# A change to a kernel

A Trainium2 kernel in raw Bass. Each change is traced through the code before it is run; then its result is given, and at the end why.

## The inputs

From the reference program:

~~~python
kernel_name = 'mk_conv_attn_hybrid_d2_conv_nhwc128_e7f0a8'
~~~

The reference program's inputs, by name, type and shape:

~~~text
x: float32 [4, 64, 64, 128]
L0_conv_w_qkv: float32 [128, 384]
L0_conv_w_out: float32 [128, 128]
L0_conv_b_out: float32 [128]
L1_attn_W_qkv: float32 [384, 128]
L1_attn_W_out: float32 [128, 128]
L1_attn_b_out: float32 [128]
L1_attn_gn_w: float32 [128]
L1_attn_gn_b: float32 [128]
L1_ffn_router_w: float32 [128, 8]
L1_ffn_router_b: float32 [8]
L1_ffn_expert_w: float32 [8, 128, 128]
L1_ffn_expert_b: float32 [8, 128]
~~~

## The kernel

This version passes the check below. Parts that the changes do not touch are left out, as marked.

~~~python
import numpy as np
import concourse.bass as bass
from concourse import mybir
from contextlib import ExitStack
F32 = mybir.dt.float32
F32R = mybir.dt.float32r
U32 = mybir.dt.uint32
I32 = mybir.dt.int32
ALU = mybir.AluOpType
ACT = mybir.ActivationFunctionType
X_AX = mybir.AxisListType.X
P = 128
B = 4
N = 64 * 64
C = 128
T = N // P
H = 4
D = C // H
CH = 512
NCH = N // CH
TPB = CH // P
G = 32
EXPERTS = 8
SCALE0 = 10.0
SCALE1 = D ** -0.5
SAFE_BOUND = 40.0
MAGIC = 0x5F3759DF
STEPS = 2 * T
SCORED = STEPS * NCH
LEAD = 1
HEADS = (range(LEAD), range(LEAD, H))
PART = (slice(0, LEAD * CH), slice(LEAD * CH, H * CH))
RING = 6
HEAD = 12
LAG = 5
def aside(jt):
    return jt % 4 == 1
ASIDE = T // 4
ADDED = [jt for jt in range(T) if not aside(jt) and jt > 3]
ADDS = 2 * (2 + len(ADDED))
ADDS0 = 14
DADDS = ASIDE - 1
MERGE0 = 2
FREE0 = 2
NORMALISED = 8
GEN = STEPS * (NCH + 1)
def bank(tile, h):
    return 7 if h < LEAD else tile % 2 * 3 + h - LEAD
def freed_by(tile, p):
    return 2 * tile - 2 if p == 0 else 2 * tile - 3
def slot(jt):
    return (jt - (jt + 2) // 4) % RING
def valued_after(jt, first):
    if first:
        return [jt - LAG] if jt >= LAG else []
    if jt < LAG:
        return [jt - LAG]
    return [] if jt == LAG else [0] if jt == LAG + 1 else [1, 2] if jt == LAG + 2 else [jt - LAG]
def held_before(jt):
    return max(w for w in range(jt - 12, jt) if not aside(w % T) and slot(w % T) == slot(jt))
def adds_until(j):
    if j < 0:
        return adds_until(T + j) - ADDS
    return 2 if j in (0, 2) else 4 if j in (1, 3) else 2 * (3 + ADDED.index(j))
HALF = T // 2
HCH = NCH // 2
NDVE = EXPERTS // 2
EBUF = 3
PRE_LINKS = 31
MIX_LINKS = 141
def hybrid_kernel(nc, x, w_qkv0, w_out0, b_out0, w_qkvT, w_outT, b_out1, gn_w, gn_b, router_w, router_b,
# ... lines 72 to 75 left out
    with ctx:
        def sb(name, shape, dt=F32, stack=ctx):
            return stack.enter_context(nc.sbuf_tensor(name, shape, dt))
        def sem(name):
            return ctx.enter_context(nc.semaphore(name))
        def settle(engine):
            engine.sem_inc(s_settled, 1)
        X = sb("X", [P, T, C])
        XT = sb("XT", [P, N])
        Q = sb("Q", [P, N])
        K = sb("K", [P, N])
        V = sb("V", [P, T, C])
        KE = sb("KE", [P, 3 * N])
        EA = sb("EA", [P, 2, H * CH])
        RM = sb("RM", [P, H, CH])
        XN = sb("XN", [P, T, C])
        E = KE[:, :].rearrange("p (r n) -> p r n", r=RING)
        SQ = KE[:, 0:2 * N].rearrange("p (m n) -> p m n", m=2)
        KT, QE, Z = KE[:, 0:N], KE[:, N:2 * N], KE[:, 2 * N:3 * N]
        QT = EA[:, :, :].rearrange("p k n -> p (k n)")
        ACC = XT[:, :].rearrange("p (g n) -> p g n", g=2)
        DACC = RM[:, :, :].rearrange("p h n -> p (h n)")
        ZX = RM[:, :, :].rearrange("p (k t) n -> p k t n", k=2)
        WQKV = sb("WQKV", [P, 3 * C])
        WOUT0 = sb("WOUT0", [P, C])
        WR = sb("WR", [P, EXPERTS])
        RB = sb("RB", [P, EXPERTS])
        BO0 = sb("BO0", [P, C])
        BO1 = sb("BO1", [P, C])
        GNW = sb("GNW", [P, C])
        GNB = sb("GNB", [P, C])
        EB = sb("EB", [P, TPB, C])
        WEXP = sb("WEXP", [P, EXPERTS, C])
        WQKV1 = sb("WQKV1", [P, 3 * C])
        WOUT1 = sb("WOUT1", [P, C])
        CONST = sb("CONST", [P, 6 * P])
        IDENT = CONST[:, 0:P]
        GAVG = CONST[:, P:2 * P]
        ONES = CONST[:, 2 * P:3 * P]
        NEG = CONST[:, 3 * P:4 * P]
        BLOCK = CONST[:, 4 * P:5 * P]
        RANK = CONST[:, 5 * P:5 * P + EXPERTS]
        ST = sb("ST", [P, T, 6])
        MV = sb("MV", [P, 2])
        SMALL = sb("SMALL", [P, 16])
        KSUM = sb("KSUM", [P, 2])
        SS = sb("SS", [P, 2, NCH])
        MXS = sb("MXS", [P, NCH])
        RT = sb("RT", [P, T])
        RU = sb("RU", [P, T])
        RA = sb("RA", [P, T])
        RY = sb("RY", [P, T])
        MEAN = sb("MEAN", [P, T])
        FLAG = sb("FLAG", [P, 1], I32)
        NIL = sb("NIL", [P, 2, 2])
        PVC = sb("PVC", [P, CH])
        REC = sb("REC", [P, CH])
        SMC = sb("SMC", [P, CH])
        Z2 = sb("Z2", [P, 2, 2 * C])
        NM = sb("NM", [P, T])
        QM = sb("QM", [P, T * H])
        QSUM = sb("QSUM", [P, T * H])
        CTX = sb("CTX", [P, C])
        AT = sb("AT", [P, C])
        AT2 = sb("AT2", [P, C])
        GA = sb("GA", [P, C])
        GB = sb("GB", [P, C])
        L = sb("L", [P, T, EXPERTS])
        PR = sb("PR", [P, T, EXPERTS])
        OH = sb("OH", [P, T, EXPERTS])
        TK = sb("TK", [P, T, EXPERTS])
        GT = sb("GT", [P, T, EXPERTS])
        G32 = sb("G32", [P, T, 32])
        GTT = sb("GTT", [P, NCH, P])
        R1 = sb("R1", [P, 4, T])
        BK8 = ctx.enter_context(nc.psum_tensor("BK8", [P, 8, CH], F32))
        BK = [BK8[:, i, :] for i in range(8)]
        PV, SM = BK[6], BK[7]
# ... lines 154 to 197 left out
        s_mix = sem("s_mix")
        s_x0 = sem("s_x0")
        s_x1 = sem("s_x1")
        s_ln = sem("s_ln")
        s_z_d = sem("s_z_d")
# ... lines 203 to 223 left out
        s_y1 = sem("s_y1")
        s_y2 = sem("s_y2")
        s_bst = sem("s_bst")
        s_gst = sem("s_gst")
        s_route = sem("s_route")
        s_rt = sem("s_rt")
        s_rte = sem("s_rte")
# ... lines 231 to 239 left out
        COMB = T * NDVE
        PAIRS = T // 2 * 3
        def expert_bank(t, part):
            return BK[1 + 2 * (t % EBUF) + part]
        def exps(jt, p):
            return EA[:, jt // 4 % 2, PART[p]] if aside(jt) else E[:, slot(jt), PART[p]]
        def head_exps(jt, h):
            columns = slice(h * CH, (h + 1) * CH)
            return EA[:, jt // 4 % 2, columns] if aside(jt) else E[:, slot(jt), columns]
        def scored(tile, p):
            first = bank(tile, HEADS[p][0])
            return BK8[:, first:first + len(HEADS[p]), :]
        k_order = (*range(HCH, NCH), *range(HCH))
        q_order = (*range(1, NCH), 0)
# ... lines 254 to 267 left out
            def load_x(b):
                for i in range(4):
                    part = slice(i * T // 4 * C, (i + 1) * T // 4 * C)
                    sp.dma_start(XN[:, :, :].rearrange("p t c -> p (t c)")[:, part], x_v[b, :, part]).then_inc(s_x_in[i], 16)
            def store(b):
                for i in range(4):
                    part = slice(i * T // 4 * C, (i + 1) * T // 4 * C)
                    sp.wait_ge(s_zs, b * PAIRS + (i + 1) * PAIRS // 4)
                    sp.dma_start(out_v[b, :, part], X[:, :, :].rearrange("p t c -> p (t c)")[:, part]).then_inc(s_x_out[i], 16)
# ... lines 277 to 306 left out
                def normalise(c):
                    after = b * NCH + c + 1
                    pool.wait_ge(s_rec, after + 1)
                    pool.wait_ge(s_pvc, after + 1)
                    nc.gpsimd.tensor_tensor(Q[:, c * CH:(c + 1) * CH], PVC[:, :], REC[:, :], ALU.mult).then_inc(s_ot, 1)
                def maxima(c):
                    pool.wait_ge(s_gmax, b * GEN + c * STEPS + (STEPS + 1))
                    settle(pool)
                    rm = RM[:, :, :].rearrange("p h n -> p (h n)")
                    nc.gpsimd.partition_all_reduce(rm, rm, P, bass.bass_isa.ReduceOp.max).then_inc(s_gred, 1)
                def accumulate(c, k):
                    chunk = b * NCH + c
                    jt = 4 * k + 1
                    for p in range(2):
                        pool.wait_ge(s_exp, chunk * STEPS + (2 * jt + p + 1))
                        settle(pool)
                        if k == 1:
                            pool.wait_ge(s_adds, chunk * ADDS + (ADDS0 + adds_until(1)))
                            settle(pool)
                        nc.gpsimd.dma_start(DACC[:, PART[p]], EA[:, k % 2, PART[p]], accum_op=ALU.add).then_inc(s_dacc[p], 16)
                    freed(c, k)
                def freed(c, k):
                    for p in range(2):
                        pool.wait_ge(s_dacc[p], (b * NCH + c) * (16 * DADDS) + 16 * k)
                    settle(pool)
                    pool.sem_inc(s_free, 1)
                def added(c, k):
                    pool.wait_ge(s_gadd, (b * NCH + c) * (2 * ASIDE) + 2 * (k + 1))
                    settle(pool)
                    for p in range(2):
                        nc.gpsimd.dma_start(NIL[:, 0, p:p + 1], NIL[:, 1, p:p + 1], accum_op=ALU.add).then_inc(s_dacc[p], 16)
                    freed(c, k)
# ... lines 339 to 375 left out
        def _(act):
            act.sem_inc(s_pvc, 1)
            with act.Fori(0, batches) as b:
# ... lines 379 to 403 left out
                def copy_out(after):
                    act.wait_ge(s_pv, after * T + HEAD)
                    act.wait_ge(s_ot, after)
                    nc.scalar.activation(PVC[:, :], PV, ACT.Copy).then_inc(s_pvc, 1)
# ... lines 408 to 417 left out
                            before = jt - 8 if aside(jt) else held_before(jt)
                            act.wait_ge(s_pv, chunk * T + (HEAD + before + 1))
                            if aside(jt) and jt != 9:
                                act.wait_ge(s_free, chunk * DADDS + (FREE0 + jt // 4 - 2 + (jt < 8)))
                            else:
                                act.wait_ge(s_adds, chunk * ADDS + (ADDS0 + adds_until(before)))
                        act.wait_ge(s_scores, b * SCORED + c * STEPS + (s + 1))
                        nc.scalar.activation(exps(jt, p), scored(c * T + jt, p).rearrange("p a n -> p (a n)"), ACT.Exp,
                                             scale=SCALE0).then_inc(s_exp, 1)
                for c in range(NCH):
                    exponentials(c)
                copy_out(b * NCH + NCH)
                def transposed(done, c):
                    act.wait_ge(s_zT, b * (2 * NCH) + done * NCH + c + 1)
                    nc.scalar.activation(XT[:, c * CH:(c + 1) * CH], BK[c], ACT.Copy).then_inc(s_zc, 1)
                def normed(half):
                    act.wait_ge(s_ln, b * 2 + half + 1)
                    chunks = range(half * HCH, (half + 1) * HCH)
                    for c in chunks[1::2]:
                        for t in range(c * TPB, (c + 1) * TPB):
                            last = nc.scalar.activation(Z[:, t * C:(t + 1) * C], X[:, t, :], ACT.Identity,
                                                        bias=NM[:, t:t + 1], scale=RY[:, t:t + 1])
                        last.then_inc(s_z_a, 1)
                    for c in chunks:
                        transposed(0, c)
                def keys(c):
                    act.wait_ge(s_k1, b * NCH + c + 1)
                    nc.scalar.activation(K[:, c * CH:(c + 1) * CH], BK[c], ACT.Copy).then_inc(s_k1c, 1)
                def values1(c):
                    act.wait_ge(s_v1, b * NCH + c + 1)
                    nc.scalar.activation(V[:, c * TPB:(c + 1) * TPB, :].rearrange("p t c -> p (t c)"), BK[c],
                                         ACT.Copy).then_inc(s_v1c, 1)
                for half in range(2):
                    chunks = range(half * HCH, (half + 1) * HCH)
                    normed(half)
                    for c in chunks:
                        keys(c)
                    if half == 0:
                        for c in chunks:
                            values1(c)
                def q_exponentials(chunks):
                    for c in chunks:
                        act.wait_ge(s_q1s, b * NCH + c + 1)
                        nc.scalar.activation(QE[:, c * CH:(c + 1) * CH], QE[:, c * CH:(c + 1) * CH],
                                             ACT.Exp).then_inc(s_q1e, 1)
                q_exponentials(range(HCH // 2))
                act.wait_ge(s_k1x, b + 1)
                for half in (1, 0):
                    kh = K[:, half * HALF * P:(half + 1) * HALF * P]
                    nc.scalar.activation(kh, kh, ACT.Exp, bias=SMALL[:, 8:9],
                                         accum_out=KSUM[:, half:half + 1]).then_inc(s_k1e, 1)
                for c in range(HCH, NCH):
                    values1(c)
                q_exponentials(range(HCH // 2, HCH))
                for i, c in enumerate(k_order):
                    act.wait_ge(s_kT, b * NCH + i + 1)
                    nc.scalar.activation(KT[:, c * CH:(c + 1) * CH], BK[c], ACT.Copy).then_inc(s_kTc, 1)
                q_exponentials(range(HCH, NCH))
                for i, c in enumerate(q_order):
                    act.wait_ge(s_qT, b * NCH + i + 1)
                    nc.scalar.activation(QT[:, c * CH:(c + 1) * CH], BK[c], ACT.Copy).then_inc(s_qTc, 1)
                for c in range(NCH):
                    transposed(1, c)
                for half in range(2):
                    pr = PR[:, half * HALF:(half + 1) * HALF, :]
                    act.wait_ge(s_rt, b * 2 + half + 1)
                    nc.scalar.activation(pr, pr, ACT.Exp).then_inc(s_rte, 1)
                for t in range(T):
                    if t % HALF == 0:
                        act.wait_ge(s_gate, b * 2 + t // HALF + 1)
                    if t % 2 == 0 and t >= 4:
                        act.wait_ge(s_zs, b * PAIRS + 3 * (t // 2 - 2) + 1)
                    act.wait_ge(s_ex, b * T + t + 1)
                    for e in range(NDVE, EXPERTS):
                        k = slice((e - NDVE) * C, (e - NDVE + 1) * C)
                        last = nc.scalar.activation(ZX[:, t // 2 % 2, t % 2, k], expert_bank(t, 1)[:, k], ACT.Copy,
                                                    scale=GT[:, t, e:e + 1])
                    last.then_inc(s_zx, 1)
        @block.vector
        def _(dve):
            v = nc.vector
            def chain(done, before):
                n = [0]
                def link(instruction):
                    n[0] += 1
                    instruction.then_inc(done, 1)
                    dve.wait_ge(done, before + n[0])
                return link, n
            def rsqrt(link, y, a, n):
                t, u = RT[:, 0:n], RU[:, 0:n]
                link(v.tensor_scalar(t.bitcast(U32), a.bitcast(U32), 1, None, ALU.logical_shift_right))
                link(v.tensor_scalar(y.bitcast(I32), t.bitcast(I32), -1.0, float(MAGIC), ALU.mult, ALU.add))
                for _ in range(3):
                    link(v.tensor_tensor(u, y, y, ALU.mult))
                    link(v.scalar_tensor_tensor(u, u, -0.5, a, ALU.mult, ALU.mult))
                    link(v.scalar_tensor_tensor(y, u, 1.5, y, ALU.add, ALU.mult))
            def statistics(c):
                for t in range(c * TPB, (c + 1) * TPB):
                    last = v.bn_stats(ST[:, t, :], X[:, t, :])
                return last
            def deviations(mix_link, half, last):
                mix_link(last)
                tiles = slice(half * HALF, (half + 1) * HALF)
                me, qe, mo, qo = (ST[:, tiles, i] for i in (1, 2, 4, 5))
                ra, rt, ru = RA[:, 0:HALF], RT[:, 0:HALF], RU[:, 0:HALF]
                v.tensor_tensor(ru, qe, qo, ALU.add)
                mix_link(v.tensor_tensor(ra, me, mo, ALU.subtract))
                v.tensor_scalar(ru, ru, 1.0 / C, 1e-5, ALU.mult, ALU.add)
                mix_link(v.tensor_tensor(rt, ra, ra, ALU.mult))
                mix_link(v.scalar_tensor_tensor(ra, rt, 0.25, ru, ALU.mult, ALU.add))
                rsqrt(mix_link, RY[:, tiles], ra, HALF)
            def layernorm(mix_link, half, last):
                mix_link(last)
                tiles = slice(half * HALF, (half + 1) * HALF)
                me, qe, mo, qo = (ST[:, tiles, i] for i in (1, 2, 4, 5))
                mean, ra, rt, ru = MEAN[:, tiles], RA[:, 0:HALF], RT[:, 0:HALF], RU[:, 0:HALF]
                v.tensor_tensor(mean, me, mo, ALU.add)
                v.tensor_tensor(ru, qe, qo, ALU.add)
                mix_link(v.tensor_tensor(ra, me, mo, ALU.subtract))
                v.tensor_scalar(mean, mean, 0.5, None, ALU.mult)
                v.tensor_scalar(ru, ru, 1.0 / C, 1e-5, ALU.mult, ALU.add)
                mix_link(v.tensor_tensor(rt, ra, ra, ALU.mult))
                mix_link(v.scalar_tensor_tensor(ra, rt, 0.25, ru, ALU.mult, ALU.add))
                rsqrt(mix_link, RY[:, tiles], ra, HALF)
                v.scalar_tensor_tensor(NM[:, tiles], mean, -1.0, RY[:, tiles], ALU.mult, ALU.mult).then_inc(s_ln, 1)
                for c in range(half * HCH, (half + 1) * HCH, 2):
                    for t in range(c * TPB, (c + 1) * TPB):
                        last = v.tensor_scalar(Z[:, t * C:(t + 1) * C], X[:, t, :], MEAN[:, t:t + 1], RY[:, t:t + 1],
                                               ALU.subtract, ALU.mult)
                    last.then_inc(s_z_d, 1)
            dve.sem_inc(s_adds, ADDS0)
            dve.sem_inc(s_merge, MERGE0)
            dve.sem_inc(s_rec, 1)
            dve.sem_inc(s_gmax, 1)
            dve.wait_ge(s_const, 12 * 16)
            dve.wait_ge(s_cmean, 1)
            for i in range(2):
                w = WEXP[:, i * NDVE:(i + 1) * NDVE, :].rearrange("p e c -> p (e c)")
                v.tensor_tensor(w, BK[i], w, ALU.add)
            v.tensor_tensor(WR[:, :], BK[2][:, 0:EXPERTS], WR[:, :], ALU.add).then_inc(s_centred, 1)
            with dve.Fori(0, batches) as b:
                pre_link, pre_n = chain(s_pre, b * PRE_LINKS)
                for c in (*range(1, NCH), 0):
                    if c:
                        dve.wait_ge(s_xT, b * NCH + c + 1)
                    else:
                        dve.wait_ge(s_raw0, b + 1)
                    last = v.bn_stats(ST[:, c, :], BK[c])
                pre_link(last)
                settle(dve)
                v.bn_aggr(MV[:, :], ST[:, 0:NCH, :].rearrange("p a s -> p (a s)")).then_inc(s_cst, 1)
                dve.wait_ge(s_gm, b * 3 + 1)
                pre_link(v.tensor_copy(SMALL[:, 0:1], BK[0][:, 0:1]))
                pre_link(v.tensor_tensor(SMALL[:, 1:2], MV[:, 0:1], SMALL[:, 0:1], ALU.subtract))
                v.scalar_tensor_tensor(SMALL[:, 2:3], SMALL[:, 1:2], SMALL[:, 1:2], MV[:, 1:2],
                                       ALU.mult, ALU.add).then_inc(s_cst, 1)
                dve.wait_ge(s_gm, b * 3 + 2)
                pre_link(v.tensor_scalar(RA[:, 0:1], BK[0][:, 1:2], 1e-5, None, ALU.add))
                rsqrt(pre_link, SMALL[:, 3:4], RA[:, 0:1], 1)
                v.scalar_tensor_tensor(SMALL[:, 4:5], SMALL[:, 0:1], -1.0, SMALL[:, 3:4],
                                       ALU.mult, ALU.mult).then_inc(s_gn, 1)
                for c in range(0, NCH, 2):
                    v.tensor_scalar(XT[:, c * CH:(c + 1) * CH], XT[:, 0:CH] if c == 0 else BK[c],
                                    SMALL[:, 0:1], SMALL[:, 3:4], ALU.subtract, ALU.mult).then_inc(s_xn_dve, 1)
                def q_maximum(c):
                    dve.wait_ge(s_sq, b * NCH + c + 1)
                    return v.reduce_max(MXS[:, c:c + 1], SQ[:, 1, c * CH:(c + 1) * CH], X_AX)
                for c in range(NCH):
                    dve.wait_ge(s_proj, b * (3 * NCH) + c + 1)
                    v.tensor_copy(K[:, c * CH:(c + 1) * CH], BK[c]).then_inc(s_copied, 1)
                for c in range(NCH):
                    if c % 2 == 0:
                        dve.wait_ge(s_proj, b * (3 * NCH) + NCH + c + 1)
                        v.tensor_copy(Q[:, c * CH:(c + 1) * CH], BK[c]).then_inc(s_copied, 1)
                    if c:
                        q_maximum(c - 1)
                pre_link(q_maximum(NCH - 1))
                v.reduce_max(RA[:, 2:3], MXS[:, :], X_AX)
                pre_link(v.reduce_sum(RA[:, 0:2], SS[:, :, :], X_AX))
                pre_link(v.tensor_scalar(RA[:, 0:3], RA[:, 0:3], 1e-24, None, ALU.max))
                rsqrt(pre_link, SMALL[:, 6:9], RA[:, 0:3], 3)
                v.tensor_tensor(SMALL[:, 9:10], SMALL[:, 6:7], SMALL[:, 7:8], ALU.mult)
                pre_link(v.tensor_tensor(SMALL[:, 10:11], SMALL[:, 7:8], SMALL[:, 8:9], ALU.mult))
                v.tensor_tensor(SMALL[:, 14:15], SMALL[:, 10:11], RA[:, 2:3], ALU.mult).then_inc(s_bound, 1)
                first, others = slice(0, CH), slice(CH, N)
                v.tensor_scalar(Q[:, first], Q[:, first], SMALL[:, 9:10], None, ALU.mult).then_inc(s_qs, 1)
                dve.wait_ge(s_gm, b * 3 + 3)
                pre_link(v.reduce_max(SMALL[0:1, 15:16], BK[7][0:1, 0:H], X_AX))
                v.tensor_scalar(FLAG[0:1, :], SMALL[0:1, 15:16], SCALE1 * safe_bound / SCALE0, None,
                                ALU.is_gt).then_inc(s_flag, 1)
                dve.wait_ge(s_qh, b * (NCH // 2) + NCH // 2)
                v.tensor_scalar(Q[:, others], Q[:, others], SMALL[:, 9:10], None, ALU.mult).then_inc(s_qs, 1)
                dve.wait_ge(s_flag, b + 1)
                dve.wait_ge(s_bias, b * 4 + 1)
                assert pre_n[0] == PRE_LINKS, pre_n
                def maxima(first):
                    for s in range(STEPS):
                        jt, p = s // 2, s % 2
                        dve.wait_ge(s_gscore, first + (s + 1))
                        rm = RM[:, HEADS[p][0]:HEADS[p][-1] + 1, :]
                        if jt == 0:
                            v.tensor_copy(rm, scored(0, p)).then_inc(s_gmax, 1)
                        else:
                            dve.wait_ge(s_gmax, first + s)
                            v.tensor_tensor(rm, scored(0, p), rm, ALU.max).then_inc(s_gmax, 1)
                def merge(chunk, par, safe):
                    if not safe:
                        dve.wait_ge(s_adds, chunk * ADDS + ADDS0)
                        dve.sem_inc(s_merge, 2)
                        return
                    dve.wait_ge(s_free, chunk * DADDS + FREE0)
                    for p in range(2):
                        acc = ACC[:, par, PART[p]]
                        dve.wait_ge(s_adds, chunk * ADDS + (ADDS0 + p - 1))
                        v.tensor_tensor(acc, acc, DACC[:, PART[p]], ALU.add).then_inc(s_merge, 1)
                def reciprocals(after, ready, row_sums):
                    dve.wait_ge(ready, after)
                    dve.wait_ge(s_ot, after)
                    v.reciprocal(REC[:, :], row_sums).then_inc(s_rec, 1)
                def attend(c, safe):
                    chunk, par = b * NCH + c, c % 2
                    def before(work):
                        if c:
                            work()
                    def direct(jt):
                        for p in range(2):
                            acc = ACC[:, par, PART[p]]
                            dve.wait_ge(s_exp, chunk * STEPS + 2 * jt + p + 1)
                            dve.wait_ge(s_adds, chunk * ADDS + (ADDS0 + adds_until(jt - 1) + p - 1))
                            v.tensor_tensor(acc, acc, exps(jt, p), ALU.add).then_inc(s_gadd, 1)
# ... lines 648 to 672 left out
                                dve.wait_ge(s_gadd, chunk * (2 * ASIDE) + 2 * (jt // 4) + p + 1)
                            dve.wait_ge(s_adds, chunk * ADDS + (ADDS0 + 2 * (2 + i) + p - 1))
                            v.tensor_tensor(acc, acc, exps(jt, p), ALU.add).then_inc(s_adds, 1)
                    if not safe and c + 1 < NCH:
                        maxima(b * GEN + c * STEPS + STEPS)
                settle(dve)
                general = dve.value_load(FLAG[0:1, 0:1], min_val=0, max_val=1)
                with dve.If(general):
                    maxima(b * GEN)
                    for c in range(NCH):
                        attend(c, False)
                    dve.sem_inc(s_gmax, STEPS)
                    dve.wait_ge(s_scores, b * SCORED + SCORED)
                    v.memset(DACC, 0.0).then_inc(s_zero, 1)
                with dve.Else():
                    dve.sem_inc(s_zero, 1)
                    dve.sem_inc(s_gmax, GEN)
                    dve.sem_inc(s_gadd, NCH * 2 * ASIDE)
                    for c in range(NCH):
                        attend(c, True)
                mix_link, mix_n = chain(s_mix, b * MIX_LINKS)
                dve.wait_ge(s_bias, b * 4 + 4)
                def onto_x(ready, done, c):
                    dve.wait_ge(ready, b * NCH + c + 1)
                    part = X[:, c * TPB:(c + 1) * TPB, :].rearrange("p t c -> p (t c)")
                    v.tensor_tensor(part, BK[c], part, ALU.add).then_inc(done, 1)
                def onto_x_and_normed(ready, done, half):
                    first = half * HCH
                    for c in range(first, first + HCH):
                        onto_x(ready, done, c)
                        if c == 1 and ready is s_y0:
                            dve.wait_ge(s_zero, b + 1)
                            merge(b * NCH + NCH, 1, True)
                        if c > first:
                            dve.wait_ge(done, b * NCH + c)
                            statistics(c - 1)
                    dve.wait_ge(done, b * NCH + first + HCH)
                    layernorm(mix_link, half, statistics(first + HCH - 1))
                onto_x_and_normed(s_y0, s_x0, 0)
                dve.sem_inc(s_smc, 1)
                reciprocals(b * NCH + NCH, s_sum, SM)
                onto_x_and_normed(s_y0, s_x0, 1)
                def k_maxima(chunks):
                    for c in chunks:
                        dve.wait_ge(s_k1c, b * NCH + c + 1)
                        v.reduce_max(MXS[:, c:c + 1], K[:, c * CH:(c + 1) * CH], X_AX).then_inc(s_k1m, 1)
                def q_shifted(chunks):
                    for c in chunks:
                        g = slice(c * TPB * H, (c + 1) * TPB * H)
                        dve.wait_ge(s_q1, b * NCH + c + 1)
                        q = BK[c].rearrange("p (g d) -> p g d", d=D)
                        e = QE[:, c * CH:(c + 1) * CH].rearrange("p (g d) -> p g d", d=D)
                        mix_link(v.reduce_max(QM[:, g], q, X_AX))
                        v.tensor_tensor(e, q, QM[:, g].unsqueeze(2).to_broadcast([P, TPB * H, D]),
                                        ALU.subtract).then_inc(s_q1s, 1)
                def q_summed(places):
                    for c in q_order[places]:
                        g = slice(c * TPB * H, (c + 1) * TPB * H)
                        dve.wait_ge(s_q1e, b * NCH + c + 1)
                        mix_link(v.reduce_sum(QSUM[:, g], QE[:, c * CH:(c + 1) * CH].rearrange("p (g d) -> p g d", d=D), X_AX))
                        v.reciprocal(QSUM[:, g], QSUM[:, g]).then_inc(s_q1r, 1)
                k_maxima(range(HCH))
                q_shifted(range(HCH // 2))
                k_maxima(range(HCH, NCH))
                dve.wait_ge(s_k1m, b * NCH + NCH)
                mix_link(v.reduce_max(SMALL[:, 10:11], MXS[:, :], X_AX))
                v.tensor_scalar(SMALL[:, 8:9], SMALL[:, 10:11], -1.0, None, ALU.mult).then_inc(s_k1x, 1)
                q_shifted(range(HCH // 2, HCH))
                q_summed(slice(0, HCH - 1))
                q_shifted(range(HCH, NCH))
                q_summed(slice(HCH - 1, HCH))
                dve.wait_ge(s_k1e, b * 2 + 2)
                mix_link(v.tensor_tensor(SMALL[:, 9:10], KSUM[:, 0:1], KSUM[:, 1:2], ALU.add))
                mix_link(v.reciprocal(SMALL[:, 11:12], SMALL[:, 9:10]))
                dve.wait_ge(s_ctx, b * 2 + 1)
                v.scalar_tensor_tensor(CTX[:, :], BK[0][:, 0:C], SMALL[:, 11:12], BLOCK,
                                       ALU.mult, ALU.mult).then_inc(s_at, 1)
                q_summed(slice(HCH, NCH))
                dve.wait_ge(s_ctx, b * 2 + 2)
                v.scalar_tensor_tensor(AT[:, :], BO1[:, :], 1.0 / H, BK[0][:, C:2 * C],
                                       ALU.mult, ALU.add).then_inc(s_at, 1)
                mix_link(v.memset(G32[:, :, :], 0.0))
                for i, c in enumerate(q_order):
                    dve.wait_ge(s_y1, b * NCH + i + 1)
                    last = v.bn_stats(ST[:, c, :], BK[c])
                mix_link(last)
                settle(dve)
                v.bn_aggr(MV[:, :], ST[:, 0:NCH, :].rearrange("p a s -> p (a s)")).then_inc(s_bst, 1)
                dve.wait_ge(s_gst, b * 2 + 1)
                mix_link(v.tensor_copy(SMALL[:, 0:1], BK[0][:, 0:1]))
                mix_link(v.tensor_tensor(SMALL[:, 1:2], MV[:, 0:1], SMALL[:, 0:1], ALU.add))
                v.scalar_tensor_tensor(SMALL[:, 2:3], SMALL[:, 1:2], SMALL[:, 1:2], MV[:, 1:2],
                                       ALU.mult, ALU.add).then_inc(s_bst, 1)
                dve.wait_ge(s_gst, b * 2 + 2)
                mix_link(v.tensor_scalar(RA[:, 0:1], BK[0][:, 1:2], -1.0, 1e-5, ALU.mult, ALU.add))
                rsqrt(mix_link, SMALL[:, 3:4], RA[:, 0:1], 1)
                mix_link(v.tensor_scalar(GA[:, :], GNW[:, :], SMALL[:, 3:4], None, ALU.mult))
                v.scalar_tensor_tensor(GB[:, :], GA[:, :], SMALL[:, 0:1], GNB[:, :], ALU.mult, ALU.add)
                mix_link(v.tensor_tensor(AT2[:, :], AT[:, :], GA[:, :], ALU.mult))
                v.scalar_tensor_tensor(AT2[:, :], GB[:, :], 1.0 / H, AT2[:, :], ALU.mult, ALU.add).then_inc(s_at, 1)
                for half in range(2):
                    chunks = range(half * HCH, (half + 1) * HCH)
                    for c in chunks:
                        onto_x(s_y2, s_x1, c)
                    for c in chunks:
                        dve.wait_ge(s_x1, b * NCH + c + 1)
                        last = statistics(c)
                    deviations(mix_link, half, last)
                def over(x2):
                    return x2.unsqueeze(2).to_broadcast([P, HALF, EXPERTS])
                def rows(x3, half):
                    return x3[:, half * HALF:(half + 1) * HALF]
                def logits(half):
                    l = rows(L, half)
                    bank = BK[7 * half][:, 0:HALF * EXPERTS].rearrange("p (t e) -> p t e", e=EXPERTS)
                    dve.wait_ge(s_route, b * 2 + half + 1)
                    mix_link(v.tensor_tensor(l, bank, over(rows(RY, half)), ALU.mult))
                    mix_link(v.tensor_tensor(l, l, RB[:, :].unsqueeze(1).to_broadcast([P, HALF, EXPERTS]), ALU.add))
                    mix_link(v.reduce_max(rows(R1[:, 0, :], half), l, X_AX))
                    v.tensor_tensor(rows(PR, half), l, over(rows(R1[:, 0, :], half)), ALU.subtract).then_inc(s_rt, 1)
                rank = RANK.unsqueeze(1).to_broadcast([P, HALF, EXPERTS])
                def probabilities(half):
                    pr, total = rows(PR, half), rows(R1[:, 1, :], half)
                    dve.wait_ge(s_rte, b * 2 + half + 1)
                    mix_link(v.reduce_sum(total, pr, X_AX))
                    mix_link(v.reciprocal(total, total))
                    mix_link(v.tensor_tensor(pr, pr, over(total), ALU.mult))
                def pick(half, best, onehot):
                    pr, top, best, onehot = (rows(x, half) for x in (PR, R1[:, 0, :], R1[:, best, :], onehot))
                    mix_link(v.reduce_max(best, pr, X_AX))
                    mix_link(v.tensor_tensor(onehot, pr, over(best), ALU.is_equal))
                    mix_link(v.tensor_tensor(onehot, onehot, rank, ALU.mult))
                    mix_link(v.reduce_max(top, onehot, X_AX))
                    mix_link(v.tensor_tensor(onehot, rank, over(top), ALU.is_equal))
                def second(half):
                    pr = rows(PR, half)
                    mix_link(v.scalar_tensor_tensor(pr, rows(OH, half), -2.0, pr, ALU.mult, ALU.add))
                    pick(half, 3, TK)
                def gates(half):
                    total, p1, p2 = (rows(R1[:, i, :], half) for i in (1, 2, 3))
                    oh, tk = rows(OH, half), rows(TK, half)
                    mix_link(v.tensor_tensor(total, p1, p2, ALU.add))
                    mix_link(v.reciprocal(total, total))
                    v.tensor_tensor(p1, p1, total, ALU.mult)
                    mix_link(v.tensor_tensor(p2, p2, total, ALU.mult))
                    v.tensor_tensor(oh, oh, over(p1), ALU.mult)
                    mix_link(v.tensor_tensor(tk, tk, over(p2), ALU.mult))
                    g = rows(G32, half)[:, :, 0:EXPERTS]
                    mix_link(v.tensor_tensor(g, oh, tk, ALU.add))
                    v.tensor_tensor(rows(GT, half), g, over(rows(RY, half)), ALU.mult).then_inc(s_gate, 1)
                def gates_out(half):
                    dve.wait_ge(s_gtT, b * 2 + half + 1)
                    v.tensor_copy(GTT[:, HCH * half:HCH * (half + 1), :].rearrange("p a n -> p (a n)"),
                                  BK[7 * half]).then_inc(s_gtc, 1)
                def combine(c):
                    part = X[:, c * TPB:(c + 1) * TPB, :].rearrange("p t c -> p (t c)")
                    dve.wait_ge(s_ebm, b * NCH + c + 1)
                    v.tensor_tensor(part, BK[7 * (c // HCH)], part, ALU.add).then_inc(s_eba, 1)
                    dve.wait_ge(s_eba, b * NCH + c + 1)
                    for t in range(c * TPB, (c + 1) * TPB):
                        dve.wait_ge(s_ex, b * T + t + 1)
                        for e in range(NDVE):
                            if e:
                                dve.wait_ge(s_comb, b * COMB + t * NDVE + e)
                            v.scalar_tensor_tensor(X[:, t, :], expert_bank(t, 0)[:, e * C:(e + 1) * C],
                                                   GT[:, t, e:e + 1], X[:, t, :], ALU.mult, ALU.add).then_inc(s_comb, 1)
                logits(0)
                probabilities(0)
                pick(0, 2, OH)
                second(0)
                gates(0)
                logits(1)
                gates_out(0)
                combine(0)
                probabilities(1)
                pick(1, 2, OH)
                combine(1)
                second(1)
                combine(2)
                gates(1)
                gates_out(1)
                combine(3)
                for c in range(HCH, NCH):
                    combine(c)
                assert mix_n[0] == MIX_LINKS, mix_n
        @block.tensor
        def _(pe):
            def mm(o, lhsT, rhs, start=True, stop=True, shared=False):
                return nc.tensor.matmul(o, lhsT, rhs, start=start, stop=stop, skip_group_check=shared)
            def transposes(dst, src, c):
                for t in range(c * TPB, (c + 1) * TPB):
                    last = nc.tensor.transpose(dst[:, (t % TPB) * P:(t % TPB + 1) * P], src(t), IDENT)
                return last
            pe.sem_inc(s_pv, HEAD)
            pe.wait_ge(s_const, 12 * 16)
            pe.wait_ge(s_eb, TPB * 16)
            for i in range(2):
                mm(BK[i], NEG, WEXP[:, i * NDVE:(i + 1) * NDVE, :].rearrange("p e c -> p (e c)"))
            mm(BK[2][:, 0:EXPERTS], NEG, WR[:, :]).then_inc(s_cmean, 1)
            pe.wait_ge(s_centred, 1)
            with pe.Fori(0, batches) as b:
                with pe.If(b):
                    pe.wait_ge(s_comb, b * COMB)
                    pe.wait_ge(s_zx, b * T)
                    settle(pe)
                for c in range(NCH):
                    if c % 2 == 0:
                        pe.wait_ge(s_x_in[c // 2], b * 16 + 16)
                    transposes(BK[c], lambda t: XN[:, t, :], c).then_inc(s_xT, 1)
                pe.wait_ge(s_raw0, b + 1)
                pe.wait_ge(s_cst, b * 2 + 1)
                mm(BK[0][:, 0:1], GAVG, MV[:, 0:1]).then_inc(s_gm, 1)
                pe.wait_ge(s_cst, b * 2 + 2)
                mm(BK[0][:, 1:2], GAVG, SMALL[:, 2:3]).then_inc(s_gm, 1)
                def projected(c, m):
                    mm(BK[c], WQKV[:, m * C:(m + 1) * C], XT[:, c * CH:(c + 1) * CH]).then_inc(s_proj, 1)
                for c in range(NCH):
                    if c % 2:
                        pe.wait_ge(s_xn_act, b * 4 + (c + 1) // 2)
                    else:
                        pe.wait_ge(s_xn_dve, b * 4 + c // 2 + 1)
                    projected(c, 1)
                for c in range(NCH):
                    pe.wait_ge(s_copied, b * (NCH + NCH // 2) + c + 1)
                    projected(c, 0)
                for c in range(NCH):
                    if c % 2:
                        pe.wait_ge(s_qh, b * (NCH // 2) + c // 2 + 1)
                    else:
                        pe.wait_ge(s_copied, b * (NCH + NCH // 2) + NCH + c // 2 + 1)
                    if c == NCH - 2:
                        pe.wait_ge(s_bound, b + 1)
                        pe.wait_ge(s_qh, b * (NCH // 2) + NCH // 2)
                        mm(BK[7][0:1, 0:H], SMALL[:, 14:15], BLOCK[:, 0:P:D]).then_inc(s_gm, 1)
                    if c == NCH - 1:
                        pe.wait_ge(s_flag, b + 1)
                    for t in range(c * TPB, (c + 1) * TPB):
                        last = mm(BK[c][:, (t % TPB) * C:(t % TPB + 1) * C], XT[:, t * P:(t + 1) * P], WQKV[:, 2 * C:3 * C])
                    last.then_inc(s_proj, 1)
                def scores(tile, p, safe):
                    c, jt = tile // T, tile % T
                    for h in HEADS[p]:
                        rows = slice(D * h, D * h + D)
                        last = mm(BK[bank(tile, h)], K[rows, jt * P:(jt + 1) * P], Q[rows, c * CH:(c + 1) * CH], stop=safe)
                    if not safe:
                        for h in HEADS[p]:
                            last = mm(BK[bank(tile, h)], NEG, RM[:, h, :], start=False)
                    last.then_inc(s_scores, 1)
                def maxima(c):
                    for s in range(STEPS):
                        jt, p = s // 2, s % 2
                        pe.wait_ge(s_gmax, b * GEN + c * STEPS + (s + 1))
                        for h in HEADS[p]:
                            rows = slice(D * h, D * h + D)
                            last = mm(BK[bank(0, h)], K[rows, jt * P:(jt + 1) * P], Q[rows, c * CH:(c + 1) * CH])
                        last.then_inc(s_gscore, 1)
                    pe.wait_ge(s_gred, b * (NCH + 1) + c + 1)
                def values(jt):
                    for h in range(H):
                        last = mm(PV[D * h:D * h + D, :], V[:, jt, D * h:D * h + D], head_exps(jt, h),
                                  start=(jt == 0), stop=(jt == T - 1))
                    last.then_inc(s_pv, 1)
                def sums(after, par, place):
                    pe.wait_ge(s_merge, after * 2 + MERGE0)
                    pe.wait_ge(s_rec, after)
                    for h in range(H):
                        a = ACC[:, par, h * CH:(h + 1) * CH]
                        last = mm(place[D * h:D * h + D, :], ONES[:, 0:D], a)
                    last.then_inc(s_sum, 1)
                def valued(tile):
                    c, jt = tile // T, tile % T
                    if jt == 0 and c:
                        pe.wait_ge(s_smc, b * NCH + c)
                    elif jt == 0:
                        pe.wait_ge(s_pvc, b * NCH + 1)
                    pe.wait_ge(s_exp, b * (STEPS * NCH) + (2 * tile + 2))
                    values(jt)
# ... lines 950 to 979 left out
                def tiles(lhsT, rhs, signal, before=None, onto=None):
                    for c in range(NCH):
                        if before:
                            before(c)
                        for t in range(c * TPB, (c + 1) * TPB):
                            last = mm(BK[c][:, (t % TPB) * C:(t % TPB + 1) * C], lhsT(t), rhs(t))
                        last.then_inc(signal, 1)
                def project(c):
                    for t in range(c * TPB, (c + 1) * TPB):
                        last = mm(BK[c][:, (t % TPB) * C:(t % TPB + 1) * C], Q[:, t * P:(t + 1) * P], WOUT0[:, :])
                    last.then_inc(s_y0, 1)
# ... lines 991 to 999 left out
                def transposed(c):
                    if c % 2:
                        pe.wait_ge(s_z_a, b * (NCH // 2) + c // 2 + 1)
                    else:
                        pe.wait_ge(s_z_d, b * (NCH // 2) + c // 2 + 1)
                    transposes(BK[c], lambda t: Z[:, t * C:(t + 1) * C], c).then_inc(s_zT, 1)
                def token_major(c, weights, signal):
                    for t in range(c * TPB, (c + 1) * TPB):
                        last = mm(BK[c][:, (t % TPB) * C:(t % TPB + 1) * C], XT[:, t * P:(t + 1) * P], weights)
                    last.then_inc(signal, 1)
                for half in range(2):
                    chunks = range(half * HCH, (half + 1) * HCH)
                    for c in chunks:
                        transposed(c)
                    for c in chunks:
                        pe.wait_ge(s_zc, b * (2 * NCH) + c + 1)
                        mm(BK[c], WQKV1[:, C:2 * C], XT[:, c * CH:(c + 1) * CH]).then_inc(s_k1, 1)
                    if half == 0:
                        pe.wait_ge(s_ot, b * NCH + NCH + 1)
                        project(7)
                    for c in chunks:
                        pe.wait_ge(s_k1c, b * NCH + c + 1)
                        token_major(c, WQKV1[:, 2 * C:3 * C], s_v1)
                    if half == 0:
                        for c in chunks:
                            pe.wait_ge(s_v1c, b * NCH + c + 1)
                            token_major(c, WQKV1[:, 0:C], s_q1)
# ... lines 1027 to 1058 left out
                pe.wait_ge(s_at, b * 3 + 3)
                tiles(lambda t: QT[:, t * P:(t + 1) * P], lambda t: AT2[:, :], s_y2)
                for half in range(2):
                    for c in range(half * HCH, (half + 1) * HCH):
                        pe.wait_ge(s_x1, b * NCH + c + 1)
                        transposes(BK[c], lambda t: X[:, t, :], c).then_inc(s_zT, 1)
                    pe.wait_ge(s_zc, b * (2 * NCH) + NCH + (half + 1) * HCH)
# ... lines 1066 to 1069 left out
                def gates(half):
                    pe.wait_ge(s_gate, b * 2 + half + 1)
                    for k in range(HCH):
                        a = HCH * half + k
                        last = nc.tensor.transpose(BK[7 * half][:, k * P:(k + 1) * P],
                                                   G32[:, TPB * a:TPB * (a + 1), :].rearrange("p t e -> p (t e)"), IDENT)
                    last.then_inc(s_gtT, 1)
                def biases(c):
                    if c % HCH == 0:
                        pe.wait_ge(s_gtc, b * 2 + c // HCH + 1)
                    else:
                        pe.wait_ge(s_eba, b * NCH + c)
                    for t in range(TPB):
                        last = mm(BK[7 * (c // HCH)][:, t * C:(t + 1) * C], GTT[:, c, :], EB[:, t, :])
                    last.then_inc(s_ebm, 1)
# ... lines 1085 to 1100 left out
_INS = ["x", "L0_conv_w_qkv", "L0_conv_w_out", "L0_conv_b_out", "L1_attn_W_qkv", "L1_attn_W_out", "L1_attn_b_out",
        "L1_attn_gn_w", "L1_attn_gn_b", "L1_ffn_router_w", "L1_ffn_router_b", "L1_ffn_expert_w", "L1_ffn_expert_b"]
def constants():
    i = np.arange(P)
    per = C // G
    rank = np.zeros((P, P))
    rank[:, 0:EXPERTS] = EXPERTS - np.arange(EXPERTS)
    return np.concatenate([
        np.eye(P), (i[:, None] // per == i[None, :] // per) / per, np.ones((P, P)), np.full((P, P), -1.0 / P),
        (i[:, None] // D == i[None, :] // D) * SCALE1, rank], axis=1).astype(np.float32)
def kernel(**inputs):
# ... lines 1112 to 1119 left out
    for n, a in given.items():
        arrays[f"in_{n}"] = np.ascontiguousarray(a)
        args.append(nc.dram_tensor(f"in_{n}", a.shape, mybir.dt.from_np(a.dtype), kind="ExternalInput").ap())
    args.append(nc.dram_tensor("out_0", (B, 64, 64, C), F32, kind="ExternalOutput").ap())
    hybrid_kernel(nc, *args)
    r = run_bass_kernel_spmd(nc, [arrays], core_ids=[0])
    return np.asarray(r.results[0]["out_0"])
~~~

## The check

Each version is built for the chip and then run in the instruction-level simulator with its race detector on. The run must end, and the outputs must be finite and agree with the reference within bounds. A version can fail by a data race, a semaphore race, a deadlock, NaN or inf, wrong values, a read of memory that it has not written, or a refusal by the build. The simulator fills memory that was never written with NaN and refuses most reads of bytes that still belong to an earlier tile. The race detector takes semaphore waits and drains, with what follows from them, as order. Queue order serves between TensorE's matmuls and transposes, except in the row-tile case below; on another engine it does not order a compute instruction's write after an earlier compute instruction's read, whatever the distance. It also counts as data races, when nothing orders them, two engines on one PSUM bank and 32-partition quadrant, reads included; two matmuls from different row tiles of one tiling mode into one bank and quadrant; and two Pool instructions in which different Q7 cores both read or both write the same 16 partitions, the cores being counted from each operand's start partition. A wait on an engine's compute instruction covers its earlier compute instructions. Most reads of SBUF or PSUM bytes last written under another tensor's name are refused, padding included.

## Change 1, to the kernel above

~~~diff
--- before.py
+++ after.py
@@ -770,14 +770,17 @@
                 v.scalar_tensor_tensor(GB[:, :], GA[:, :], SMALL[:, 0:1], GNB[:, :], ALU.mult, ALU.add)
                 mix_link(v.tensor_tensor(AT2[:, :], AT[:, :], GA[:, :], ALU.mult))
                 v.scalar_tensor_tensor(AT2[:, :], GB[:, :], 1.0 / H, AT2[:, :], ALU.mult, ALU.add).then_inc(s_at, 1)
-                for half in range(2):
-                    chunks = range(half * HCH, (half + 1) * HCH)
-                    for c in chunks:
-                        onto_x(s_y2, s_x1, c)
-                    for c in chunks:
+                def half_statistics(half):
+                    for c in range(half * HCH, (half + 1) * HCH):
                         dve.wait_ge(s_x1, b * NCH + c + 1)
                         last = statistics(c)
-                    deviations(mix_link, half, last)
+                    return last
+                for c in range(HCH):
+                    onto_x(s_y2, s_x1, c)
+                last = half_statistics(0)
+                for c in range(HCH, NCH):
+                    onto_x(s_y2, s_x1, c)
+                deviations(mix_link, 0, last)
                 def over(x2):
                     return x2.unsqueeze(2).to_broadcast([P, HALF, EXPERTS])
                 def rows(x3, half):
@@ -837,10 +840,12 @@
                             v.scalar_tensor_tensor(X[:, t, :], expert_bank(t, 0)[:, e * C:(e + 1) * C],
                                                    GT[:, t, e:e + 1], X[:, t, :], ALU.mult, ALU.add).then_inc(s_comb, 1)
                 logits(0)
+                last = half_statistics(1)
                 probabilities(0)
                 pick(0, 2, OH)
                 second(0)
                 gates(0)
+                deviations(mix_link, 1, last)
                 logits(1)
                 gates_out(0)
                 combine(0)
~~~

### Trace

1. The diff, in order.
 - Hunk 1, helper: the half loop becomes `half_statistics(half)`, which waits on `s_x1`, issues `bn_stats` from X into ST, and returns the last one.
 - Hunk 1, order: `onto_x` for c = 0..3, statistics of half 0, `onto_x` for c = 4..7, then `deviations(mix_link, 0, last)`. This touches X, BK[0..7], `s_y2`, `s_x1`, ST, RA/RT/RU, RY and `s_mix`.
 - Hunk 2, first line: `last = half_statistics(1)` goes between `logits(0)` and `probabilities(0)`.
 - Hunk 2, second line: `deviations(mix_link, 1, last)` goes between `gates(0)` and `logits(1)`.

2. Moving `onto_x` 4..7 ahead of `deviations(0)`: can it wait on something that now comes later? `onto_x` waits only on `s_y2`, at b*8+c+1. PE raises that in `tiles(..., s_y2)`, which has no `before` and issues all eight chunks after `s_at` reaches b*3+3. That third `s_at` comes from the AT2 instruction before hunk 1, so no cycle forms. PE's later wait on `s_x1` is met by the same increments, now earlier for c = 4..7.

3. Bank use in `onto_x`: BK[c] is read by VectorE after `s_y2`, and PE's next printed write to BK[c] is the `transposes(BK[c], ...)` after `s_x1` reaches c+1. That pairing is unchanged. Lines 1066-1069 (presumably the router matmuls) are left out and nothing is concluded from them.

4. Does the late statistics call read X or ST in a bad state? `half_statistics(1)` waits for `s_x1` at b*8+5..8, so X chunks 4..7 are written. X is next written by `combine(0)`, after `deviations(1)`. ST tiles 16..31 are written only by that call and read only in `deviations(1)`. RY tiles 16..31 are first read in `logits(1)`, which follows. RA, RT and RU are used by no step between. These buffers are sound.

5. Now the chain counter. `link` does `n[0] += 1`, `instruction.then_inc(done, 1)`, `dve.wait_ge(done, before + n[0])`. The increment sits on the instruction, wherever that was issued; the wait sits where `link` is called. The chain therefore needs each linked instruction to be issued in the order in which links are counted. Does `last` keep that order in both new places?

6. Half 0, by numbers. Links before `deviations(0)`: two `layernorm` calls of 4 + 11 = 15 each give 30; `q_shifted` 8 gives 38; k maximum 39; `q_summed` 8 gives 47; KSUM 2 gives 49; G32 50; `bn_stats` 51; SMALL 2 gives 53; RA 54; `rsqrt` 11 gives 65; GA 66; AT2 67. Link 68 is `mix_link(last)` for half 0. Between that `bn_stats` and the call stand only four `onto_x`, which increment `s_x1`, not `s_mix`. So `s_mix` goes 67, then 68 by the statistics, and the wait for 68 means what it says. This move is harmless.

7. Half 1, by numbers. `deviations(0)` takes 68..82. `logits(0)` takes 83, 84, 85. Then the sixteen `bn_stats` are issued; the last of them will carry an `s_mix` increment, since `mix_link(last)` in `deviations(1)` attaches one to it. `probabilities(0)` takes 86, 87, 88; `pick(0)` 89..93; `second(0)` 94..99; `gates(0)` 100..104. Only then does `deviations(1)` count `last` as 105. The total stays 82 + 22 + 15 + 22 = 141, so `assert mix_n[0] == MIX_LINKS` holds and the build does not object.

8. At run time the value differs from the count. With `s_mix` at 85 after `logits(0)` (relative to b*141), the last `bn_stats` raises it to 86 before `reduce_sum(total, pr, X_AX)` has finished. The wait behind `reduce_sum` asks for 86, so it is met by the `bn_stats`. Next, `reciprocal(total, total)` starts, reading R1[:, 1, 0:16], which `reduce_sum` is writing. Does any other wait order these two? `s_rte` is waited on before `reduce_sum`, and nothing lies between the two instructions but the 86 wait.

9. Does the engine itself order them? The Trainium skill's VectorE page states that the DRAIN between consecutive operations does not make a same-engine read-after-write safe, and that stale reads were measured without a semaphore. The check likewise gives queue order no force between these two VectorE instructions. So the write and the read of `total` are unordered.

10. The shift persists. The wait for 87 is met when `reduce_sum` completes, so `pr * over(total)` is not ordered after `reciprocal`. A middle trip: in `pick`, the wait behind `best` (89) is met by link 88, so `is_equal` reads R1 best without order after its `reduce_max`. The last trip: the wait for 104 is met by `tk` (link 103), so the GT multiply reads `g` without order after `g`'s write. The wait for 105 at `deviations(1)` is met when `g` lands, and from there the chain is level again; ST is safe by then.

11. Could this be named a semaphore race instead? All `s_mix` increments come from VectorE in queue order, and the `bn_stats` precedes `reduce_sum` on that engine, so the 86 wait has one definite meeting increment, merely the wrong one. What is left unordered is the data in `total`. No wait is starved, since increments only arrive early, so a hang does not follow.

12. Weighing: the moves in hunk 1 close, and no new operand or buffer is introduced. The late-counted `last` of half 1 makes every wait from `probabilities(0)` to `gates(0)` one increment too weak, on every schedule. The first casualty in the first batch is `reciprocal(total, total)` against `reduce_sum(total, pr, X_AX)`. The forecast is a data race in SBUF on R1; wrong values are possible on hardware but met after it.

Verdict before the run: it fails with a data race (chance of passing: 4 in 100).

### Result

The version failed with a data race.

~~~text
RaceCondition: Single-core race (core 0)
READ(R1) without proper synchronization with prior op WRITE(R1) which is DVE instruction #695, but this READ is only synchronized with DVE instructions through #694.
Prior Instruction I-16296 : DVE TensorReduce wait:S[s_rte]>=R[DVE_tmp_16040] out=[dt.float32@R1_set+32:[[128, 128], [1, 16]]] in=[dt.float32@PR_set:[[256, 128], [8, 16], [1, 8]]] op=AluOpType.add axis=AxisListType.X  update:S[s_mix]++1
Current Instruction I-16300 : DVE Reciprocal wait:S[s_mix]>=R[DVE_tmp_16297] out=[dt.float32@R1_set+32:[[128, 128], [1, 16]]] in=[dt.float32@R1_set+32:[[128, 128], [1, 16]]]  update:S[s_mix]++1
~~~

## Trying a fix

Steps 5 to 10 found this fault. DVE #695, I-16296, is `reduce_sum` writing R1; the wait on `s_mix` of I-16300, the `reciprocal`, is met by the earlier `bn_stats` and orders it only through #694. The statistics need linking before `probabilities(0)`.

~~~diff
--- before.py
+++ after.py
@@ -516,6 +516,5 @@
                     last = v.bn_stats(ST[:, t, :], X[:, t, :])
                 return last
-            def deviations(mix_link, half, last):
-                mix_link(last)
+            def deviations(mix_link, half):
                 tiles = slice(half * HALF, (half + 1) * HALF)
                 me, qe, mo, qo = (ST[:, tiles, i] for i in (1, 2, 4, 5))
@@ -781,5 +780,6 @@
                 for c in range(HCH, NCH):
                     onto_x(s_y2, s_x1, c)
-                deviations(mix_link, 0, last)
+                mix_link(last)
+                deviations(mix_link, 0)
                 def over(x2):
                     return x2.unsqueeze(2).to_broadcast([P, HALF, EXPERTS])
@@ -841,10 +841,10 @@
                                                    GT[:, t, e:e + 1], X[:, t, :], ALU.mult, ALU.add).then_inc(s_comb, 1)
                 logits(0)
-                last = half_statistics(1)
+                mix_link(half_statistics(1))
                 probabilities(0)
                 pick(0, 2, OH)
                 second(0)
                 gates(0)
-                deviations(mix_link, 1, last)
+                deviations(mix_link, 1)
                 logits(1)
                 gates_out(0)
~~~

The half 1 `bn_stats` now counts as link 86 where it is issued, so `reduce_sum` is 87 and each later wait matches its own instruction. `deviations` makes 14 links, with one link outside each call, so the total stays 141. The wait for 86 also completes the reads of X and writes of ST. Half 0 keeps its order. The early statistics and late deviations stay; the remaining risk is a second fault that the first one hid. Chance of passing: 93 in 100.

The patched version passed the check.

The run confirms that the patched version ends, gives values within bounds and shows no race in the simulator; it was not run on a chip. The patch cures the fault. Both statistics calls and the late `deviations` stay where the change put them. VectorE now waits for the half 1 `bn_stats` before it issues `probabilities(0)`. No other printed place needs mending.

## Why change 1 failed

The deciding rule, from `chain` in the code: every counted wait is sure to cover its own instruction only if links are counted in the order in which the linked instructions are issued. Before the change, `deviations` was called right after its statistics, with no other link between.

A chip would be exposed too: the Trainium skill's VectorE page reports stale same-engine reads measured on trn2 between consecutive operations with no semaphore. This kernel on a chip: not run.

The trace in hindsight. Steps 5, 7 and 8 decided it, and they hold. The message confirms the pair of step 8; it does not show the later weak waits of step 10, which follow from the same offset.

Recounted for the failing version: 67 links precede half 0's `mix_link(last)`; then come 68 to 82, 83 to 85, 86 to 104 and 105 to 119, and 22 more make 141. In the patched version the half 1 statistics are link 86 and the total is the same.

Step 6, that the half 0 move is harmless, fits the code and the passing run: the patched version still links those statistics after the four `onto_x`. Step 3 set aside left-out lines, and nothing in the finding rests on them. Step 4 is too wide where it says that ST tiles 16 to 31 are written only by `half_statistics(1)` and read only in `deviations(1)`, and that RY tiles 16 to 31 are first read in `logits(1)`: earlier in each batch the statistics for `layernorm` write those ST tiles, and `layernorm` for half 1 reads them and writes and reads those RY tiles. Apart from `rsqrt` inside `deviations(1)`, which reads those RY tiles as it computes them, its statements hold from the moved statistics to `logits(1)`, which is all that the finding needs.

To carry over. When an instruction is moved apart from the call that counts its semaphore increment, check that no other counted link on that semaphore is issued in between, or that something else orders what those links' waits have to cover; a correct total, such as `MIX_LINKS`, does not show it.
